# A change to a kernel

A Trainium2 kernel in raw Bass. Each change is traced through the code before it is run; then its result is given, and at the end why.

## The inputs

From the reference program:

~~~python
kernel_name = 'mk_adaln_ffn_d1_seqx_r8_1971d6'
~~~

The reference program's inputs, by name, type and shape:

~~~text
x: float32 [32, 128, 128]
fside_BxS_0: float32 [32, 128]
itok_BxSxS_0_4: int32 [32, 128, 128]
fside_BxSxS_0: float32 [32, 128, 128]
cond_2048: float32 [32, 256]
mask_BxS_ff1: float32 [32, 128]
mask_BxS_ff0: float32 [32, 128]
L0_cond_init_mem: float32 [1, 128]
L0_cond_w_qin: float32 [128, 128]
L0_cond_b_qin: float32 [128]
L0_cond_w_pl: float32 [128, 128]
L0_cond_b_pl: float32 [128]
L0_cond_w_pc: float32 [128, 128]
L0_cond_b_pc: float32 [128]
L0_cond_w_q: float32 [128, 384]
L0_cond_b_q: float32 [128]
L0_cond_w_k: float32 [128, 384]
L0_cond_b_k: float32 [128]
L0_cond_w_v: float32 [128, 384]
L0_cond_b_v: float32 [128]
L0_cond_w_pk: float32 [128, 128]
L0_cond_b_pk: float32 [128]
L0_cond_w_pv: float32 [128, 128]
L0_cond_b_pv: float32 [128]
L0_cond_w_mu: float32 [128, 256]
L0_cond_b_mu: float32 [128]
L0_cond_w_cb: float32 [128, 256]
L0_cond_b_cb: float32 [128]
L0_ffn_in_proj_w: float32 [384, 128]
L0_ffn_in_proj_b: float32 [384]
L0_ffn_out_proj_w: float32 [128, 128]
L0_ffn_out_proj_b: float32 [128]
L0_ffn_ln1_g: float32 [128]
L0_ffn_ln1_b: float32 [128]
L0_ffn_ln2_g: float32 [128]
L0_ffn_ln2_b: float32 [128]
L0_ffn_w_group: float32 [128, 4]
L0_ffn_b_group: float32 [4]
L0_ffn_w_expert: float32 [4, 128, 2]
L0_ffn_b_expert: float32 [4, 2]
L0_ffn_w1: float32 [8, 128, 256]
L0_ffn_b1: float32 [8, 256]
L0_ffn_w2: float32 [8, 256, 128]
L0_ffn_b2: float32 [8, 128]
~~~

## The kernel

This version passes the check below. Parts that the changes do not touch are left out, as marked.

~~~python
from contextlib import ExitStack
import numpy as np
import concourse.bass as bass
from concourse import mybir
F32 = mybir.dt.float32
BF16 = mybir.dt.bfloat16
I32 = mybir.dt.int32
ALU = mybir.AluOpType
ACT = mybir.ActivationFunctionType
AX_X = mybir.AxisListType.X
B, N, D = 32, 128, 128
TOK = B * N
GB = 4
G = B // GB
GT = GB * N
T_ITER = 4
TYPES = 4
ALPHA = 0.2
BIG = float(2.0 ** 53)
NPART = 3
QK = 2 * TYPES
WCOLS = {}
def _columns():
    at = 0
    for name, n in (("bias", 24), ("fside", B), ("qin", D), ("qt", T_ITER * D), ("pk", D), ("pv", D),
                    ("w1t", TYPES), ("w2t", TYPES), ("wk", 3 * D), ("wq", 3 * D), ("v", 3 * D), ("pl", D), ("pc", D),
                    ("mu", 2 * D), ("cb", 2 * D), ("wi", 3 * D), ("wo", D), ("gate", D)):
        WCOLS[name] = (at, at + n)
        at += n
    return at
NW = _columns()
BIAS = {n: i for i, n in enumerate(("qin", "pl", "pc", "q", "k", "mu", "cb", "pk", "pv", "qt0", "qt1", "qt2",
                                    "qt3", "init", "iq", "ik", "ln1g", "ln1b"))}
NW_FIRST = WCOLS["wk"][0]
RCOLS = {"iv": (0, 128), "bo": (128, 256), "ln1g": (256, 384), "ln1b": (384, 512), "ln2g": (512, 640),
         "ln2b": (640, 768), "gate": (768, 780), "bv": (780, 908)}
NR = 908
HEADS = 16
HD = D // HEADS
VW = HD + 1
VWIN = 56
VROW = 192
EXPERTS, FF = 8, 256
GROUPS_E = 4
REGION = TOK + N
ROW = 260
TILES = TOK // N + EXPERTS - 1
SLOTS = TILES + 1
RING = 8
DUMMY = EXPERTS * REGION
W1ROW = FF + FF // 128
FAR = 1 << 20
EPS = 1e-5
CCOLS = {"ident": (0, 128), "ones": (128, 256), "kmask": (256, 260), "qind": (260, 264), "isq": (264, 268),
         "isk": (268, 272), "hmask": (272, 288), "pref": (288, 292), "iota": (292, 300), "base": (300, 308),
         "half": (308, 312), "before": (312, 440), "start": (440, 472), "upto": (472, 536), "tile": (536, 576),
         "regionT": (576, 584)}
NC = 584
WORK = 16000
def shape_constants():
    c = np.zeros((128, NC), np.float32)
    c[:, 0:128] = np.eye(128)
    c[:, 128:256] = 1.0
    for row in range(128):
        b, r = divmod(row, 32)
        part, j = divmod(r, QK)
        if part >= NPART:
            continue
        if j < TYPES:
            c[row, 260 + j] = 1.0
            c[row, 264 + b] = 1.0
        else:
            c[row, 256 + j - TYPES] = 1.0
            c[row, 268 + b] = 1.0
    for p in range(128):
        c[p, 272 + p // HD] = 1.0
    c[:, 288:292] = np.arange(GROUPS_E, 0, -1)
    c[:, 292:300] = np.arange(EXPERTS) - EXPERTS
    c[:, 300:308] = np.arange(EXPERTS) * REGION
    c[:, 308:312] = -0.5
    c[:, 312:440] = np.triu(np.ones((128, 128)), 1)
    c[:, 440:472] = np.arange(32) * N
    c[:, 472:536] = np.tril(np.ones((8, 8))).reshape(-1)
    c[:, 536:576] = np.arange(40)
    c[:, 576:584] = REGION
    return c
def build(nc, x, xT, adj, mask, weights, rowvecs, consts, ids, w1, w2, b2, out):
    sorted_rows = nc.dram_tensor("sorted_rows", (DUMMY + N, ROW), F32, kind="Internal").ap()
    with ExitStack() as ctx:
        def sb(name, shape, dt=F32):
            return ctx.enter_context(nc.sbuf_tensor(name, shape, dt))
        def sem(name):
            return ctx.enter_context(nc.semaphore(name))
# ... lines 94 to 100 left out
        room_v = sb("room_v", [128, 2 * TOK])
        room_w = sb("room_w", [128, WORK])
        penalty = room_p[:, :].bitcast(BF16).rearrange("p (b i m) -> p b i m", b=B, i=TYPES)
        pl_t = room_v[:, 0:TOK]
        adj_s = ctx_t[:, :].bitcast(I32)
        vx = room_v[:, TOK:2 * TOK].rearrange("p (b d) -> p b d", b=B)
        k_m = [room_p[:, :].rearrange("p (h n) -> p h n", h=HEADS),
               room_v[:, :].rearrange("p (h n) -> p h n", h=HEADS)]
        used = {"a": 0, "b": 0, "c": 0}
        rooms = {"a": (room_w, WORK), "b": (room_w, WORK), "c": (room_p, 2 * TOK)}
        def carve(phase, shape, dt=F32):
            n = int(np.prod(shape[1:]))
            words = n if dt != BF16 else n // 2
            room, size = rooms[phase]
            ap = room[:, used[phase]:used[phase] + words]
            used[phase] += words
            assert used[phase] <= size, (phase, used[phase])
            if dt != F32:
                ap = ap.bitcast(dt)
            names = "abcde"[:len(shape) - 1]
            return ap.rearrange(f"p ({' '.join(names)}) -> p {' '.join(names)}", **dict(zip(names, shape[1:])))
        def A(*shape, dt=F32):
            return carve("a", shape, dt)
        def Bf(*shape, dt=F32):
            return carve("b", shape, dt)
        def Cf(*shape, dt=F32):
            return carve("c", shape, dt)
        mask_b = A(128, TOK)
        qkx = A(128, B, T_ITER, QK)
        w_v = A(128, 2, GB, 2, D + QK)
        ck_w2 = A(128, T_ITER * B, TYPES)
        bk_w2 = A(128, T_ITER * B * TYPES)
        key_fold = A(128, 3, T_ITER, B, TYPES)
        kbias = A(128, T_ITER, B, TYPES)
        shared = used["a"]
        w_x = A(128, B, D + TYPES + T_ITER * TYPES)
        used["a"] = shared
        plpc = A(128, 2, GT)
        v_s = A(128, 2, GB, D)
        logit = A(128, GB, N)
        leaky = A(128, GB, N)
        expo = A(128, GB, N)
        prob = A(128, GB, N)
        prob_t = A(128, GB, N)
        msg_s = A(128, GT)
        ctx_raw = A(128, GT)
        t_rhs = sb("t_rhs", [128, TYPES, N], BF16)
        t_lhs = sb("t_lhs", [128, GB, N], BF16)
        q_base = sb("q_base", [128, B])
        elu_z = sb("elu_z", [128, B])
        elu_n = sb("elu_n", [128, B])
        elu_e = sb("elu_e", [128, B])
        elu_s = sb("elu_s", [128, B])
        cmd = sb("cmd", [128, T_ITER, B])
        ck = sb("ck", [128, T_ITER * B])
        cv = sb("cv", [128, T_ITER, B])
        bq_w1 = sb("bq_w1", [128, TYPES])
        query_fold = sb("query_fold", [128, 3, TYPES])
        qbias = sb("qbias", [128, TYPES])
        qk = sb("qk", [128, GB, QK])
        res1 = sb("res1", [128, GB, QK])
        parts = sb("parts", [128, GB, 32], BF16)
        sel_s = sb("sel_s", [128, N], BF16)
        neg_top = sb("neg_top", [128, GB])
        shift = sb("shift", [128, GB])
        total = sb("total", [128, GB])
        inv = sb("inv", [128, GB])
        xc_s = Bf(128, 2, GT)
        q_s = Bf(128, 2, GT)
        k_s = Bf(128, GT)
        v_a = Bf(128, 2, GB, VROW)
        ex = Bf(128, 2, 4, N)
        ex_t = Bf(128, 2, 4, N)
# ... lines 174 to 249 left out
        def W(name, c=0, n=D):
            a = WCOLS[name][0] + c * D
            return w[:, a:a + n]
        def bias(name):
            a = WCOLS["bias"][0] + BIAS[name]
            return w[:, a:a + 1]
        def C(name):
            a, b = CCOLS[name]
            return cst[:, a:b]
        def R(name):
            a, b = RCOLS[name]
            return rowv[:, a:b]
        def bank(name, shape, dt=F32):
            return ctx.enter_context(nc.psum_tensor(name, shape, dt))
        PC = bank("PC", [128, GT])
        V = bank("V", [128, GB, 256])
        T0 = bank("T0", [128, TYPES, N])
        T1 = bank("T1", [128, TYPES, N])
        PT = bank("PT", [128, GB, N])
        M = bank("M", [128, GB, N])
        U = bank("U", [128, GT])
        TB = [T0, T1]
        SEL = PT[:, 0, 0:N // 2].bitcast(BF16)
        SB = [T0, T1]
        PB = [PT, M]
        OB = [PC[:, :].rearrange("p (h d) -> p h d", h=4), U[:, :].rearrange("p (h d) -> p h d", h=4)]
        X0 = V[:, 0:2, :].rearrange("p a c -> p (a c)")
        X1 = V[:, 2:4, :].rearrange("p a c -> p (a c)")
        XT = [T0[:, 0, :], T1[:, 0, :]]
        HT = [PC[:, 0:FF], U[:, 0:FF]]
        YB = [X0[:, 0:D], X1[:, 0:D]]
# ... lines 281 to 299 left out
        def S(name):
            if name not in sems:
                sems[name] = sem(name)
            return sems[name]
        STEPS = T_ITER * G
        UNITS = GB * HEADS // 4
        def groups(eng, body):
            body(0, 0, False, True)
            with eng.Fori(0, (G - 2) // 2) as pair:
                body(2 * pair + 1, 1, True, True)
                body(2 * pair + 2, 0, True, True)
            body(G - 1, 1, True, False)
        def tiles(eng, slot_of):
            for k in range(RING):
                slot_of(k, k)
            with eng.Fori(1, SLOTS // RING) as lap:
                for r in range(RING):
                    slot_of(RING * lap + r, r)
            for k in range(SLOTS, SLOTS + LAST):
                slot_of(k, k % RING)
        def tile_turn(k, r):
            return 2 * (k - r) + 16
        ROUTE = 23
        TOP_LINK, DIFF_LINK, HOT_LINK, SLOT_LINK = 1, 11, 13, 21
        LAST = 6
        def rounds(eng, step):
            with eng.Fori(0, T_ITER - 1) as t:
                for g in range(G):
                    step(t, g, True, True)
            for g in range(G):
                s = (T_ITER - 1) * G + g
                step(T_ITER - 1, g, s + 1 < STEPS, s + 2 < STEPS)
        def after(t, g, k):
            return t + (g + k) // G, (g + k) % G
        def vx_out(copy, eng, read, pair):
            eng.wait_ge(vx_mm, pair + 1)
            bs = slice(2 * pair, 2 * pair + 2)
            vb = V[:, 2 * (pair % 2):2 * (pair % 2) + 2, :]
            copy(vx[:, bs, :], vb[:, :, 0:D])
            copy(qkx[:, bs, :, 0:TYPES], vb[:, :, D:D + TYPES].unsqueeze(2).broadcast_to([128, 2, T_ITER, TYPES]))
            copy(qkx[:, bs, :, TYPES:QK], vb[:, :, D + TYPES:D + TYPES * (1 + T_ITER)]
                 .rearrange("p b (t i) -> p b t i", i=TYPES)).then_inc(read, 1)
        block = ctx.enter_context(nc.Block())
        @block.sync
        def _(sp):
# ... lines 345 to 352 left out
            x_rows = x.rearrange("b n d -> n b d")
            sp.wait_ge(S("u_out"), STEPS + 1)
            sp.dma_start(rows[:, :, D:2 * D], x_rows[:, 0:GB, :]).then_inc(S("in_rows"), 16)
            with sp.Fori(1, G) as g:
# ... lines 357 to 371 left out
            def load_tile(k, r):
                at = sp.value_load(row_i[0:1, bass.ds(k, 1)], min_val=0, max_val=DUMMY)
                sp.dma_start(tile_s[:, r, :], sorted_rows[bass.ds(at, N), :]).then_inc(S(f"in_tile{r}"), 16)
# ... lines 375 to 385 left out
        def _(pool):
# ... lines 387 to 398 left out
            def key_columns(t, g):
                pool.tensor_copy(w_v[:, g % 2, :, :, D + TYPES:D + QK],
                                 key_fold[:, 1:3, bass.ds(t, 1), g * GB:(g + 1) * GB, :]
                                 .rearrange("p c t b i -> p (t b) c i")).then_inc(wv_ready, 1)
# ... lines 403 to 405 left out
            for g in range(G):
                pool.wait_ge(vx_act, g + 1)
                pool.wait_ge(vx_dve, g + 1)
                bs = slice(g * GB, (g + 1) * GB)
                pool.tensor_tensor(vx[:, bs, :], vx[:, bs, :], R("bv").unsqueeze(1).broadcast_to([128, GB, D]), ALU.add)\
                    .then_inc(S("vx_ready"), 1)
            pool.wait_ge(v_done, 1)
            key_columns(0, 2)
            def masked_context(s, t, g):
                pool.wait_ge(S("u_out"), s + 2)
                cols = slice(g * GT, (g + 1) * GT)
                pool.tensor_tensor(ctx_t[:, cols], ctx_raw[:, :], mask_b[:, cols], ALU.mult).then_inc(ctx_done, 1)
            def step(t, g, front, ahead):
                s = t * G + g
                last_round = isinstance(t, int) and t == T_ITER - 1
                if not (last_round and s + 3 >= STEPS):
                    pool.wait_ge(v_done, s + 2)
                    key_columns(*after(t, g, 3))
                if not last_round:
                    masked_context(s, t, g)
            rounds(pool, step)
            pool.wait_ge(ctx_done, STEPS)
            pool.memset(v_a[:, :, :, :], 0.0).then_inc(S("va_zero"), 1)
            pool.wait_ge(S("va_zero"), 1)
# ... lines 430 to 432 left out
            def norm1_power(p):
                pool.wait_ge(S("var_ready"), p + 1)
                pool.tensor_tensor(rstd[:, :], ve[:, :], C("half"), ALU.pow).then_inc(S("rstd_ready"), 1)
            def rows_x1(p):
                pool.wait_ge(S("xn_ready"), p + 1)
                bc = lambda n: R(n).unsqueeze(1).broadcast_to([128, GB, D])
                pool.tensor_tensor(x1_g[:, :, :], xn[:, :, :], bc("ln1g"), ALU.mult).then_inc(S("x1g_ready"), 1)
                pool.wait_ge(S("x1g_ready"), p + 1)
                pool.wait_ge(S("in_rows"), 16 * (p + 1))
                pool.tensor_tensor(rows[:, :, 0:D], x1_g[:, :, :], bc("ln1b"), ALU.add).then_inc(S("row_x1"), 1)
                pool.tensor_copy(rows[:, :, 2 * D + 1:2 * D + 2].bitcast(I32),
                                 id_s[:, bass.ds(p * GB, GB)].unsqueeze(2)).then_inc(S("row_x1"), 1)
            def scatter(p):
                pool.wait_ge(S("route_chain"), p * ROUTE + SLOT_LINK)
                pool.wait_ge(S("row_x1"), 2 * (p + 1)).then_inc(S("passed"), 1)
                for b in range(GB):
                    pool.indirect_dma_start(sorted_rows, bass.IndirectOffsetOnAxis(ap=slot_i[:, b:b + 1], axis=0),
                                            rows[:, b, :], None, bounds_check=DUMMY - 1, oob_is_err=False)\
                        .then_inc(S("scattered"), 16)
            def mask_heads(g, par):
                pool.wait_ge(S("key_ready"), g + 1)
                for h in (4, 5, 6, 7, 12, 13, 14, 15):
                    pool.tensor_tensor(k_m[par][:, h, :], k_s[:, :], C("hmask")[:, h:h + 1].broadcast_to([128, GT]),
                                       ALU.mult).then_inc(S("km_pool"), 1)
            def body(g, par, prev, nxt):
                if prev:
                    norm1_power(g - 1)
                    rows_x1(g - 1)
                if nxt:
                    mask_heads(g + 1, 1 - par)
                if prev:
                    scatter(g - 1)
            mask_heads(0, 0)
            pool.wait_ge(S("u_out"), STEPS + 1)
            pool.memset(pad_row[:, :], 0.0).then_inc(S("pad_ready"), 1)
            pool.wait_ge(S("pad_ready"), 1)
# ... lines 469 to 475 left out
            def slot_of(k, r):
                static = isinstance(k, int)
                if not (static and (k < 3 or k - 3 >= SLOTS)):
                    t, rr = k - 3, (r - 3) % RING
# ... lines 480 to 497 left out
        def _(pe):
# ... lines 499 to 503 left out
            for t in range(T_ITER):
                mm = pe.matmul(M[:, t, 0:B], W("qt", t), q_base[:, :], start=True, stop=True)
            mm.then_inc(cmd_mm, 1)
            pe.wait_ge(cmd_ready, T_ITER)
            cmds = cmd[:, :, :].rearrange("p t b -> p (t b)")
# ... lines 509 to 516 left out
            for c in range(3):
                mm = pe.matmul(U[:, TYPES * c:TYPES * (c + 1)], W("wq", c),
                               w[:, WCOLS["w1t"][0]:WCOLS["w1t"][1]], start=True, stop=True)
            mm.then_inc(qfold_mm, 1)
            pe.wait_ge(in_c, 16)
            pe.wait_ge(ck_ready, 1)
# ... lines 523 to 535 left out
            for b in range(B):
                if b % 2 == 0 and b >= GB:
                    pe.wait_ge(vx_act if b % GB == 0 else vx_dve, b // GB)
                mm = pe.matmul(V[:, b % GB, 0:D + TYPES * (1 + T_ITER)], x_t[:, b * N:(b + 1) * N], w_x[:, b, :],
                               start=True, stop=True)
                if b % 2:
                    mm.then_inc(vx_mm, 1)
            def pc(s, g):
                pe.wait_ge(ctx_done, s + 1)
                pe.wait_ge(plpc_done, s)
                pe.matmul(PC[:, :], W("pc"), ctx_t[:, g * GT:(g + 1) * GT], start=True, stop=True).then_inc(pc_done, 1)
            def v_context(s, g, b):
                pe.wait_ge(wv_ready, s + 1)
                pe.wait_ge(qk_done, s)
                pe.wait_ge(v_evac, s)
                pe.matmul(V[:, b, 0:D + QK], ctx_t[:, g * GT + b * N:g * GT + (b + 1) * N],
                          w_v[:, g % 2, b, 0, :], start=b % 2 == 0, stop=False)
            def v_product(s, g):
                pe.wait_ge(plpc_done, s + 1)
                for b in range(GB):
                    mm = pe.matmul(V[:, b, 0:D + QK], plpc[:, g % 2, b * N:(b + 1) * N],
                                   w_v[:, g % 2, b, 1, :], start=False, stop=b % 2 == 1)
                mm.then_inc(v_done, 1)
            def sel(s):
                pe.wait_ge(parts_done, s + 1)
                if not (isinstance(s, int) and s < 2):
                    pe.wait_ge(pt_evac, s - 1)
                pe.transpose(SEL, parts[:, :, :].rearrange("p b r -> p (b r)"), ident_h[:, :]).then_inc(sel_done, 1)
            def scores(s, g, bs):
                pe.wait_ge(ops_done, s + 1)
                for b in bs:
                    if b == GB // 2:
                        pe.wait_ge(S("lhs_done"), s + 1)
                    pe.wait_ge(red_done, s * GB + max(b - 1, 0))
                    bk = TB[b % 2][:, :, :].rearrange(flat)
                    pe.matmul(bk, ident_h[:, :], penalty[:, g * GB + b, :, :].rearrange("p i m -> p (i m)"),
                              start=True, stop=False)
                    pe.matmul(bk, t_lhs[:, b, :], t_rhs[:, :, :].rearrange("p i m -> p (i m)"),
                              start=False, stop=True).then_inc(t_done, 1)
            def turn(s):
                pe.wait_ge(prob_done, s + 1)
                pe.wait_ge(sel_copied, STEPS if isinstance(s, int) and s + 1 == STEPS else s + 2)
                for b in range(GB):
                    mm = pe.transpose(PT[:, b, :], prob[:, b, :], C("ident"))
                mm.then_inc(pt_done, 1)
            def message(s, g):
                pe.wait_ge(pt_evac, s + 1)
                pe.wait_ge(v_evac, s + 1)
                pe.wait_ge(msg_evac, s + 1)
                for b in range(GB):
                    mm = pe.matmul(M[:, b, :], v_s[:, g % 2, b, :], prob_t[:, b, :], start=True, stop=True)
                mm.then_inc(msg_done, 1)
            def update_context(s, g):
                pe.wait_ge(S("u_out"), s + 1)
                pe.matmul(U[:, :], W("mu", 0), ctx_t[:, g * GT:(g + 1) * GT], start=True, stop=False)
            def update_message(s, g):
                pe.wait_ge(msg_evac, s + 2)
                pe.matmul(U[:, :], W("mu", 1), msg_s[:, :], start=False, stop=True).then_inc(mu_done, 1)
            pe.wait_ge(qbias_ready, 1)
            pe.wait_ge(kbias_ready, 1)
            pc(0, 0)
            pe.wait_ge(S("wv_query"), 2)
            pe.wait_ge(vx_act, B // GB)
            pe.wait_ge(vx_dve, B // GB)
            for b in range(GB):
                v_context(0, 0, b)
            v_product(0, 0)
            pc(1, 1)
            pe.wait_ge(consts_ready, 2)
            sel(0)
            for b in range(GB):
                v_context(1, 1, b)
            v_product(1, 1)
            pe.wait_ge(pl_done, G)
            pe.wait_ge(pen_done, TYPES)
            scores(0, 0, range(GB))
            pe.wait_ge(sel_copied, 1)
            sel(1)
            def step(t, g, front, ahead):
                s, n, m = t * G + g, (g + 1) % G, (g + 2) % G
                if ahead:
                    pc(s + 2, m)
                update_context(s, g)
                if isinstance(t, int) and g == G - 1:
                    query(0, 0)
                    key(0, 0)
                if front:
                    scores(s + 1, n, (0, 1))
                turn(s)
                for h in range(2):
                    if ahead:
                        v_context(s + 2, m, 2 * h)
                        v_context(s + 2, m, 2 * h + 1)
                    if front:
                        scores(s + 1, n, (2 + h,))
                message(s, g)
                if ahead:
                    v_product(s + 2, m)
                if isinstance(t, int) and g == G - 2:
                    pe.wait_ge(qk_done, STEPS)
                    pe.wait_ge(v_evac, STEPS)
                    pe.wait_ge(S("u_out"), STEPS - G + 2)
                    cond(0, 0)
                    cond_rest(0)
                if isinstance(t, int) and g == G - 1:
                    value(0, 0)
                update_message(s, g)
                if ahead:
                    sel(s + 2)
            def cond(g, par):
                pe.matmul(X0, W("cb", 0), x_t[:, bass.ds(g * GT, GT)], start=True, stop=False)
            def cond_rest(g):
                pe.matmul(X0, W("cb", 1), ctx_t[:, bass.ds(g * GT, GT)], start=False, stop=True).then_inc(S("cond_mm"), 1)
            def query(g, par):
                pe.wait_ge(S("cond_ready"), g + 1)
                pe.matmul(X1, W("wi", 0), xc_s[:, par, :], start=True, stop=True).then_inc(S("query_mm"), 1)
            def key(g, par):
                pe.wait_ge(S("cond_ready"), g + 1)
                pe.matmul(X0, W("wi", 1), xc_s[:, par, :], start=True, stop=True).then_inc(S("key_mm"), 1)
            def value(g, par):
                pe.wait_ge(S("key_ready"), g + 1)
                for b in range(GB):
                    mm = pe.matmul(X0[:, b * N:(b + 1) * N], xc_s[:, par, b * N:(b + 1) * N], W("wi", 2),
                                   start=True, stop=True)
                mm.then_inc(S("value_mm"), 1)
            def head_scores(u, g, par, j):
                b, q = divmod(j, 4)
                pe.wait_ge(S("query_ready"), g + 1)
                if b == 0:
                    pe.wait_ge(S("km_dve") if q % 2 == 0 else S("km_pool"), 8 * g + 4 * (q // 2 + 1))
                if not (isinstance(u, int) and u < 2):
                    pe.wait_ge(S("ex_ready"), 4 * (u - 1))
                pe.matmul(SB[j % 2][:, :, :].rearrange(flat), q_s[:, par, b * N:(b + 1) * N],
                          k_m[par][:, 4 * q:4 * q + 4, b * N:(b + 1) * N], start=True, stop=True)\
                    .then_inc(S("scores_mm"), 1)
            def turn_exps(u, j):
                pe.wait_ge(S("ex_ready"), 4 * (u + 1))
                if not (isinstance(u, int) and u < 2):
                    pe.wait_ge(S("ext_ready"), u - 1)
                for h in range(4):
                    mm = pe.transpose(PB[j % 2][:, h, :], ex[:, j % 2, h, :], C("ident"))
                mm.then_inc(S("ext_mm"), 1)
            def weigh(u, g, par, j):
                b, q = divmod(j, 4)
                pe.wait_ge(S("ext_ready"), u + 1)
                pe.wait_ge(S("value_ready"), g + 1)
                if not (isinstance(u, int) and u < 2):
                    pe.wait_ge(S("o_ready"), u - 1)
                for h in range(4):
                    at = VW * (4 * q + h)
                    mm = pe.matmul(OB[j % 2][:, h, 0:VWIN], ex_t[:, j % 2, h, :], v_a[:, par, b, at:at + VWIN],
                                   start=True, stop=True)
                mm.then_inc(S("o_mm"), 1)
            def turn_heads(p):
                pe.wait_ge(S("on_ready"), p + 1)
                for b in range(GB):
                    mm = pe.transpose(X0[:, b * N:(b + 1) * N], o_n[:, b, :], C("ident"))
                mm.then_inc(S("ot_mm"), 1)
            def residual(p, par, b):
                pe.wait_ge(S("ot_ready"), p + 1)
                cols = slice(b * N, (b + 1) * N)
                pe.matmul(X1[:, cols], xc_s[:, par, cols], C("ident"), start=True, stop=False)
                pe.matmul(X1[:, cols], o_t[:, cols], W("wo"), start=False, stop=True).then_inc(S("h_mm"), 1)
            def turn_norm(p):
                pe.wait_ge(S("xn_ready"), p + 1)
                for b in range(GB):
                    mm = pe.transpose(X1[:, b * N:(b + 1) * N], xn[:, b, :], C("ident"))
                mm.then_inc(S("x1t_mm"), 1)
            def gate(p):
                pe.wait_ge(S("x1t_ready"), p + 1)
                for b in range(GB):
                    mm = pe.matmul(X0[:, b * N:b * N + 12], x1_t[:, b * N:(b + 1) * N], W("gate")[:, 0:12],
                                   start=True, stop=True)
                mm.then_inc(S("gate_mm"), 1)
            def rank(p):
                pe.wait_ge(S("route_chain"), p * ROUTE + HOT_LINK)
                pe.matmul(X1[:, 0:GB * EXPERTS], before_h[:, :], oh_h[:, :, :].rearrange("p b e -> p (b e)"),
                          start=True, stop=False)
                for b in range(GB - 1):
                    later = GB - 1 - b
                    pe.matmul(X1[:, (b + 1) * EXPERTS:GB * EXPERTS].rearrange("p (b e) -> p b e", b=later),
                              ones_h[:, :], oh_h[:, b, :].unsqueeze(1).broadcast_to([128, later, EXPERTS]),
                              start=False, stop=False)
                pe.matmul(X1[:, 0:GB * EXPERTS].rearrange("p (b e) -> p b e", b=GB), ones_h[:, :],
                          cs_h[:, :].unsqueeze(1).broadcast_to([128, GB, EXPERTS]), start=False, stop=True)\
                    .then_inc(S("rank_mm"), 1)
            rounds(pe, step)
            pe.wait_ge(S("u_out"), STEPS + 1)
            pe.wait_ge(S("halves_ready"), 2)
            head_scores(0, 0, 0, 0)
# ... lines 726 to 777 left out
            def slot_of(k, r):
                i = r % 2
                static = isinstance(k, int)
                if not (static and k >= SLOTS):
                    pe.wait_ge(S(f"in_tile{r}"), tile_turn(k, r))
# ... lines 783 to 785 left out
                if not (static and (k < 2 or k - 2 >= SLOTS)):
# ... lines 787 to 790 left out
                    for f in range(2):
                        mm = pe.matmul(HT[i][:, f * N:(f + 1) * N], w1_r[:, (r - 2) % 4, f * 128:(f + 1) * 128],
                                       xt_s[:, i, :], start=True, stop=True)
                    mm.then_inc(S("ht_mm"), 1)
                if not (static and (k < 4 or k - 4 >= SLOTS)):
                    e = pe.value_load(exp_i[0:1, bass.ds(k - 4, 1)], min_val=0, max_val=EXPERTS - 1)
# ... lines 797 to 799 left out
                    for f in range(2):
                        mm = pe.matmul(YB[i], ht_s[:, i, f * N:(f + 1) * N], w2_s[:, bass.ds(e * FF + f * D, D)],
                                       start=(f == 0), stop=(f == 1))
                    mm.then_inc(S("y_mm"), 1)
            pe.wait_ge(S("in_experts"), 48)
            pe.wait_ge(S("table_ready"), 2)
            tiles(pe, slot_of)
        @block.vector
        def _(dve):
# ... lines 809 to 820 left out
            def v_columns(batches):
                dve.tensor_copy(w_x[:, batches, 0:D], W("v", 0).unsqueeze(1).broadcast_to([128, B // 2, D]))\
                    .then_inc(wv_const, 1)
# ... lines 824 to 853 left out
            for pair in range(1, B // 2, 2):
                vx_out(dve.tensor_copy, dve, vx_dve, pair)
            dve.wait_ge(vx_act, B // GB)
            dve.wait_ge(vx_dve, B // GB)
            dve.wait_ge(qbias_ready, 1)
            dve.wait_ge(kbias_ready, 1)
            dve.tensor_tensor(qkx[:, :, :, 0:TYPES], qkx[:, :, :, 0:TYPES],
                              qbias[:, :].unsqueeze(1).unsqueeze(1).broadcast_to([128, B, T_ITER, TYPES]), ALU.add)\
                .then_inc(S("qkx_ready"), 1)
            dve.tensor_tensor(qkx[:, :, :, TYPES:QK], qkx[:, :, :, TYPES:QK],
                              kbias[:, :, :, :].rearrange("p t b i -> p b t i"), ALU.add).then_inc(S("qkx_ready"), 1)
            dve.wait_ge(S("qkx_ready"), 2)
            dve.wait_ge(S("vx_ready"), G)
            dve.wait_ge(pl_done, G)
            def pl_times_pc(s, g):
                dve.wait_ge(pc_done, s + 1)
                dve.scalar_tensor_tensor(plpc[:, g % 2, :], PC[:, :], bias("pc"), pl_t[:, g * GT:(g + 1) * GT],
                                         ALU.add, ALU.mult).then_inc(plpc_done, 1)
            def score_columns(s, t, g):
                dve.wait_ge(v_done, s + 1)
                dve.tensor_tensor(qk[:, :, :], V[:, :, D:D + QK],
                                  qkx[:, g * GB:(g + 1) * GB, bass.ds(t, 1), :].rearrange("p b t j -> p (b t) j"),
                                  ALU.add).then_inc(qk_done, 1)
                dve.wait_ge(qk_done, s + 1)
                dve.tensor_copy(parts[:, :, 0:QK], qk[:, :, :]).then_inc(hi_done, 1)
            def score_parts(s):
                dve.wait_ge(hi_done, s + 1)
                dve.tensor_tensor(res1[:, :, :], qk[:, :, :], parts[:, :, 0:QK], ALU.subtract).then_inc(res1_done, 1)
                dve.wait_ge(res1_done, s + 1)
                dve.tensor_copy(parts[:, :, QK:2 * QK], res1[:, :, :]).then_inc(mid_done, 1)
                dve.wait_ge(mid_done, s + 1)
                dve.tensor_tensor(parts[:, :, 2 * QK:3 * QK], res1[:, :, :], parts[:, :, QK:2 * QK], ALU.subtract)\
                    .then_inc(parts_done, 1)
            def v_out(s, g):
                dve.tensor_tensor(v_s[:, g % 2, :, :], V[:, :, 0:D], vx[:, g * GB:(g + 1) * GB, :], ALU.add)\
                    .then_inc(v_evac, 1)
            def score_operands(s):
                dve.wait_ge(sel_done, s + 1)
                if not (isinstance(s, int) and s == 0):
                    dve.wait_ge(S("lhs_done"), s)
                dve.tensor_copy(sel_s[:, :], SEL).then_inc(sel_copied, 1)
                dve.wait_ge(sel_copied, s + 1)
                if not (isinstance(s, int) and s == 0):
                    dve.wait_ge(t_done, s * GB)
                for i in range(TYPES):
                    dve.tensor_scalar(t_rhs[:, i, :], sel_s[:, :], C("kmask")[:, i:i + 1], C("qind")[:, i:i + 1],
                                      ALU.mult, ALU.add)
                for b in range(GB // 2):
                    op = dve.tensor_scalar(t_lhs[:, b, :], sel_s[:, :], C("isq")[:, b:b + 1], C("isk")[:, b:b + 1],
                                           ALU.mult, ALU.add)
                op.then_inc(ops_done, 1)
            def leaky_out(s, h):
                bs = slice(2 * h, 2 * h + 2)
                dve.wait_ge(red_done, s * GB + 2 * h + 2)
                dve.scalar_tensor_tensor(leaky[:, bs, :], logit[:, bs, :], ALPHA, logit[:, bs, :], ALU.mult, ALU.max)\
                    .then_inc(leaky_done, 1)
            def scores_out(s):
                for b in range(GB):
                    dve.wait_ge(t_done, s * GB + b + 1)
                    dve.tensor_reduce(logit[:, b, :], TB[b % 2][:, :, :].rearrange("p i m -> p m i"), AX_X, ALU.max)\
                        .then_inc(red_done, 1)
                leaky_out(s, 0)
                dve.wait_ge(red_done, (s + 1) * GB)
                dve.tensor_reduce(neg_top[:, :], logit[:, :, :], AX_X, ALU.max, negate=True).then_inc(top_done, 1)
                leaky_out(s, 1)
                dve.wait_ge(top_done, s + 1)
                dve.scalar_tensor_tensor(shift[:, :], neg_top[:, :], ALPHA, neg_top[:, :], ALU.mult, ALU.min)\
                    .then_inc(shift_done, 1)
            def inverse(s):
                dve.wait_ge(exp_done, (s + 1) * GB)
                dve.reciprocal(inv[:, :], total[:, :]).then_inc(inv_done, 1)
            pl_times_pc(0, 0)
            score_columns(0, 0, 0)
            v_out(0, 0)
            score_parts(0)
            pl_times_pc(1, 1)
            score_operands(0)
            score_columns(1, 0, 1)
            v_out(1, 1)
            score_parts(1)
            scores_out(0)
            inverse(0)
            score_operands(1)
            def step(t, g, front, ahead):
                s = t * G + g
                tn, n = after(t, g, 2)
                if ahead:
                    pl_times_pc(s + 2, n)
                if front:
                    scores_out(s + 1)
                if ahead:
                    score_columns(s + 2, tn, n)
                    v_out(s + 2, n)
                    score_parts(s + 2)
                if front:
                    inverse(s + 1)
                if ahead:
                    score_operands(s + 2)
            def mask_heads(g, par, heads):
                dve.wait_ge(S("key_ready"), g + 1)
                for h in heads:
                    dve.tensor_scalar(k_m[par][:, h, :], k_s[:, :], C("hmask")[:, h:h + 1], None, ALU.mult)\
                        .then_inc(S("km_dve"), 1)
            def value_out(g, par):
                dve.wait_ge(S("value_mm"), g + 1)
                dve.wait_ge(S("va_ones"), 2)
                dst = v_a[:, par, :, 0:HEADS * VW].rearrange("p b (h c) -> p b h c", c=VW)
                for b in range(GB):
                    op = dve.tensor_tensor(dst[:, b, :, 0:HD],
                                           X0[:, b * N:(b + 1) * N].rearrange("p (h c) -> p h c", c=HD),
                                           R("iv").rearrange("p (h c) -> p h c", c=HD), ALU.add)
                op.then_inc(S("value_ready"), 1)
            def row_tops(u, j):
                i = j % 2
                dve.wait_ge(S("scores_mm"), u + 1)
                if not (isinstance(u, int) and u < 2):
                    dve.wait_ge(S("ex_ready"), 4 * (u - 1))
                dve.tensor_reduce(neg_head[:, i, :], SB[i][:, :, :], AX_X, ALU.max, negate=True)\
                    .then_inc(S("top_ready"), 1)
            def sums_out(u, par, j):
                b, q = divmod(j, 4)
                dve.wait_ge(S("o_mm"), u + 1)
                dve.tensor_copy(o_a[:, par, b * HEADS + 4 * q:b * HEADS + 4 * q + 4, :], OB[j % 2][:, :, 0:VW])\
                    .then_inc(S("o_ready"), 1)
            def heads_out(p, par):
                dve.wait_ge(S("o_ready"), (p + 1) * UNITS)
                dve.reciprocal(rden[:, :], o_a[:, par, :, HD]).then_inc(S("rden_ready"), 1)
                dve.wait_ge(S("rden_ready"), p + 1)
                dve.tensor_tensor(o_n[:, :, :].rearrange("p b (h c) -> p (b h) c", c=HD), o_a[:, par, :, 0:HD],
                                  rden[:, :].unsqueeze(2).broadcast_to([128, GB * HEADS, HD]), ALU.mult)\
                    .then_inc(S("on_ready"), 1)
            def residual_out(p):
                dve.wait_ge(S("h_mm"), (p + 1) * GB)
                dve.tensor_tensor(h_s[:, :, :], X1.rearrange("p (b d) -> p b d", b=GB),
                                  R("bo").unsqueeze(1).broadcast_to([128, GB, D]), ALU.add).then_inc(S("h_ready"), 1)
            def norm1_stats(p):
                dve.wait_ge(S("h_ready"), p + 1)
                for b in range(GB):
                    op = dve.bn_stats(stats[:, b, :], h_s[:, b, :])
                op.then_inc(S("stats_ready"), 1)
            def norm1_variance(p):
                dve.wait_ge(S("stats_ready"), p + 1).then_inc(S("passed"), 1)
                for b in range(GB):
                    op = dve.bn_aggr(mv[:, b, :], stats[:, b, :])
                op.then_inc(S("mv_ready"), 1)
                dve.wait_ge(S("mv_ready"), p + 1)
                dve.tensor_scalar(ve[:, :], mv[:, :, 1], EPS, None, ALU.add).then_inc(S("var_ready"), 1)
            def norm1_out(p):
                dve.wait_ge(S("rstd_ready"), p + 1)
                for b in range(GB):
                    op = dve.tensor_scalar(xn[:, b, :], h_s[:, b, :], mv[:, b, 0:1], rstd[:, b:b + 1],
                                           ALU.subtract, ALU.mult)
                op.then_inc(S("xn_ready"), 1)
# ... lines 1007 to 1070 left out
            dve.tensor_copy(before_h[:, :], C("before")).then_inc(S("halves_ready"), 1)
# ... lines 1072 to 1077 left out
            value_out(0, 0)
            dve.wait_ge(S("u_out"), STEPS + 1)
            row_tops(0, 0)
            row_tops(1, 1)
# ... lines 1082 to 1106 left out
            ROUTE_SLOTS = {10: range(0, 5), 11: range(5, 10), 12: range(10, 13), 13: (), 14: range(13, 19),
# ... lines 1108 to 1118 left out
            def then(ins):
                done[0] += 1
                ins.then_inc(S("table_chain"), 1)
                dve.wait_ge(S("table_chain"), done[0])
# ... lines 1123 to 1145 left out
            def slot_of(k, r):
                static = isinstance(k, int)
                last, i, ri = k - LAST, r % 2, (r - LAST) % 4
                fresh, qi, qq = k - 4, (r - 4) % 4, (r - 4) % RING
# ... lines 1150 to 1183 left out
        def _(act):
# ... lines 1185 to 1209 left out
            def probabilities_out(s):
                act.wait_ge(pt_done, s + 1)
                act.activation(prob_t[:, :, :], PT[:, :, :], ACT.Copy).then_inc(pt_evac, 1)
            def message_out(s, t, g):
                act.wait_ge(msg_done, s + 1)
                for b in range(GB):
                    scale = cv[:, bass.ds(t, 1), g * GB + b:g * GB + b + 1].rearrange("p t b -> p (t b)")
                    op = act.activation(msg_s[:, b * N:(b + 1) * N], M[:, b, :], ACT.Copy, scale=scale)
                op.then_inc(msg_evac, 1)
            def exps(s):
                if not (isinstance(s, int) and s == 0):
                    act.wait_ge(prob_done, s)
                act.wait_ge(shift_done, s + 1)
                for b in range(GB):
                    act.wait_ge(leaky_done, 2 * s + b // 2 + 1)
                    act.activation(expo[:, b, :], leaky[:, b, :], ACT.Exp, bias=shift[:, b:b + 1],
                                   accum_out=total[:, b:b + 1]).then_inc(exp_done, 1)
            def probabilities(s):
                act.wait_ge(inv_done, s + 1)
                if not (isinstance(s, int) and s == 0):
                    act.wait_ge(pt_done, s)
                for b in range(GB):
                    op = act.activation(prob[:, b, :], expo[:, b, :], ACT.Copy, scale=inv[:, b:b + 1])
                op.then_inc(prob_done, 1)
            def left_operands(s):
                act.wait_ge(sel_copied, s + 1)
                if not (isinstance(s, int) and s == 0):
                    act.wait_ge(t_done, s * GB)
                for b in range(GB // 2, GB):
                    op = act.activation(t_lhs[:, b, :], sel_s[:, :], ACT.Identity, scale=C("isq")[:, b:b + 1],
                                        bias=C("isk")[:, b:b + 1])
                op.then_inc(S("lhs_done"), 1)
            def context(s, t, g):
                if isinstance(t, int) and t == T_ITER - 1:
                    act.wait_ge(mu_done, s + 1)
                    act.activation(ctx_t[:, g * GT:(g + 1) * GT], U[:, :], ACT.Identity, bias=bias("mu"))\
                        .then_inc(S("u_out"), 1)
                else:
                    act.wait_ge(ctx_done, G + s)
                    act.wait_ge(mu_done, s + 1)
                    act.activation(ctx_raw[:, :], U[:, :], ACT.Identity, bias=bias("mu")).then_inc(S("u_out"), 1)
            act.wait_ge(cv_ready, 1)
            left_operands(0)
            exps(0)
            left_operands(1)
            probabilities(0)
            def step(t, g, front, ahead):
                s = t * G + g
                probabilities_out(s)
                message_out(s, t, g)
                if isinstance(t, int) and g == G - 2:
                    cond_out(0, 0)
                if front:
                    exps(s + 1)
                context(s, t, g)
                if front:
                    probabilities(s + 1)
                if ahead:
                    left_operands(s + 2)
                if isinstance(t, int) and g == G - 2:
                    query_out(0, 0)
                    key_out(0, 0)
            def cond_out(g, par):
                act.wait_ge(S("cond_mm"), g + 1)
                act.activation(xc_s[:, par, :], X0, ACT.Identity, bias=bias("cb")).then_inc(S("cond_ready"), 1)
            def query_out(g, par):
                act.wait_ge(S("query_mm"), g + 1)
                act.activation(q_s[:, par, :], X1, ACT.Identity, scale=float(HD) ** -0.5, bias=iq_s[:, :]).then_inc(S("query_ready"), 1)
            def key_out(g, par):
                act.wait_ge(S("key_mm"), g + 1)
                act.activation(k_s[:, :], X0, ACT.Identity, bias=bias("ik")).then_inc(S("key_ready"), 1)
            def exponentials(u, j):
                i = j % 2
                act.wait_ge(S("top_ready"), u + 1)
                if not (isinstance(u, int) and u < 2):
                    act.wait_ge(S("ext_mm"), u - 1)
                for h in range(4):
                    act.activation(ex[:, i, h, :], SB[i][:, h, :], ACT.Exp, bias=neg_head[:, i, h:h + 1])\
                        .then_inc(S("ex_ready"), 1)
            def turned_out(u, j):
                i = j % 2
                act.wait_ge(S("ext_mm"), u + 1)
                if not (isinstance(u, int) and u < 2):
                    act.wait_ge(S("o_mm"), u - 1)
                act.activation(ex_t[:, i, :, :], PB[i][:, :, :], ACT.Copy).then_inc(S("ext_ready"), 1)
            def heads_turned(p):
                act.wait_ge(S("ot_mm"), p + 1)
                act.activation(o_t[:, :], X0, ACT.Copy).then_inc(S("ot_ready"), 1)
            def norm1_turned(p):
                act.wait_ge(S("x1t_mm"), p + 1)
                act.activation(x1_t[:, :], X1, ACT.Identity, scale=bias("ln1g"), bias=bias("ln1b"))\
                    .then_inc(S("x1t_ready"), 1)
            def gate_exps(p):
                act.wait_ge(S("route_chain"), p * ROUTE + DIFF_LINK)
                act.activation(eg[:, :, :], dg[:, :, :], ACT.Exp).then_inc(S("gate_exps"), 1)
                act.activation(ee[:, :], nd[:, :], ACT.Exp).then_inc(S("gate_exps"), 1)
            act.activation(iq_s[:, :], bias("iq"), ACT.Copy, scale=float(HD) ** -0.5).then_inc(S("iq_ready"), 1)
            act.wait_ge(S("iq_ready"), 1)
            rounds(act, step)
            act.wait_ge(S("u_out"), STEPS + 1)
            exponentials(0, 0)
            exponentials(1, 1)
# ... lines 1312 to 1341 left out
            def slot_of(k, r):
                static = isinstance(k, int)
                if not (static and k >= SLOTS):
                    e = act.value_load(exp_i[0:1, bass.ds(k, 1)], min_val=0, max_val=EXPERTS - 1)
# ... lines 1346 to 1368 left out
def kernel(**inputs):
    import concourse.bacc as bacc
    from concourse.bass_utils import run_bass_kernel_spmd
    a = {k: np.asarray(v) for k, v in inputs.items()}
    nc = bacc.Bacc("TRN2", target_bir_lowering=False, num_devices=1)
    arrays = layouts(a)
    aps = {n: nc.dram_tensor(n, v.shape, mybir.dt.from_np(v.dtype), kind="ExternalInput").ap()
           for n, v in arrays.items()}
    aps["out"] = nc.dram_tensor("out", (TOK, D), F32, kind="ExternalOutput").ap()
    build(nc, **aps)
    r = run_bass_kernel_spmd(nc, [arrays], core_ids=[0])
    return r.results[0]["out"].reshape(B, N, D)
def layouts(a):
# ... lines 1382 to 1384 left out
    def chunks(m):
        return m.reshape(m.shape[0], -1, 128).transpose(2, 1, 0).reshape(128, -1)
    cols = np.zeros((128, 24), np.float32)
    for n, v in (("qin", c["b_qin"]), ("pl", c["b_pl"]), ("pc", c["b_pc"]), ("q", c["b_q"]), ("k", c["b_k"]),
                 ("mu", c["b_mu"]), ("cb", c["b_cb"]), ("pk", c["b_pk"]), ("pv", c["b_pv"]), ("qt0", bqt[0]),
                 ("qt1", bqt[1]), ("qt2", bqt[2]), ("qt3", bqt[3]), ("init", c["init_mem"][0]),
# ... lines 1391 to 1396 left out
    pieces = {"qin": c["w_qin"].T, "pk": c["w_pk"].T, "pv": c["w_pv"].T,
              "qt": qt[:T_ITER].transpose(2, 0, 1).reshape(128, -1), "wq": c["w_q"], "wk": c["w_k"],
              "fside": a["fside_BxS_0"].T, "w1t": wes[:TYPES, :D].T, "w2t": wes[:TYPES, D:].T,
              "pl": c["w_pl"].T, "pc": c["w_pc"].T, "v": chunks(c["w_v"]), "mu": chunks(c["w_mu"]),
              "cb": chunks(c["w_cb"]), "wi": f["in_proj_w"].T, "wo": f["out_proj_w"].T, "gate": gates, "bias": cols}
    rowvecs = np.concatenate([f["in_proj_b"][2 * D:], f["out_proj_b"], f["ln1_g"], f["ln1_b"], f["ln2_g"],
# ... lines 1403 to 1416 left out
~~~

## The check

Each version is built for the chip and then run in the instruction-level simulator with its race detector on. The run must end, and the outputs must be finite and agree with the reference within bounds. A version can fail by a data race, a semaphore race, a deadlock, NaN or inf, wrong values, a read of memory that it has not written, or a refusal by the build. The simulator fills memory that was never written with NaN and refuses most reads of bytes that still belong to an earlier tile.

## Change 1, to the kernel above

~~~diff
--- before.py
+++ after.py
@@ -611,37 +611,37 @@
             scores(0, 0, range(GB))
             pe.wait_ge(sel_copied, 1)
             sel(1)
+            pc(2, 2)
             def step(t, g, front, ahead):
                 s, n, m = t * G + g, (g + 1) % G, (g + 2) % G
-                if ahead:
-                    pc(s + 2, m)
-                update_context(s, g)
-                if isinstance(t, int) and g == G - 1:
+                last_round = isinstance(t, int)
+                if last_round and g == G - 1:
                     query(0, 0)
                     key(0, 0)
                 if front:
                     scores(s + 1, n, (0, 1))
                 turn(s)
-                for h in range(2):
-                    if ahead:
-                        v_context(s + 2, m, 2 * h)
-                        v_context(s + 2, m, 2 * h + 1)
-                    if front:
-                        scores(s + 1, n, (2 + h,))
+                if front:
+                    scores(s + 1, n, (2, 3))
+                if ahead:
+                    for b in range(GB):
+                        v_context(s + 2, m, b)
+                    v_product(s + 2, m)
                 message(s, g)
+                if not (last_round and s + 3 >= STEPS):
+                    pc(s + 3, (g + 3) % G)
                 if ahead:
-                    v_product(s + 2, m)
-                if isinstance(t, int) and g == G - 2:
+                    sel(s + 2)
+                update_context(s, g)
+                if last_round and g == G - 2:
                     pe.wait_ge(qk_done, STEPS)
                     pe.wait_ge(v_evac, STEPS)
                     pe.wait_ge(S("u_out"), STEPS - G + 2)
                     cond(0, 0)
                     cond_rest(0)
-                if isinstance(t, int) and g == G - 1:
+                if last_round and g == G - 1:
                     value(0, 0)
                 update_message(s, g)
-                if ahead:
-                    sel(s + 2)
             def cond(g, par):
                 pe.matmul(X0, W("cb", 0), x_t[:, bass.ds(g * GT, GT)], start=True, stop=False)
             def cond_rest(g):
@@ -934,21 +934,22 @@
             scores_out(0)
             inverse(0)
             score_operands(1)
+            pl_times_pc(2, 2)
             def step(t, g, front, ahead):
                 s = t * G + g
                 tn, n = after(t, g, 2)
-                if ahead:
-                    pl_times_pc(s + 2, n)
                 if front:
                     scores_out(s + 1)
                 if ahead:
                     score_columns(s + 2, tn, n)
+                    score_parts(s + 2)
                     v_out(s + 2, n)
-                    score_parts(s + 2)
                 if front:
                     inverse(s + 1)
                 if ahead:
                     score_operands(s + 2)
+                if not (isinstance(t, int) and s + 3 >= STEPS):
+                    pl_times_pc(s + 3, (g + 3) % G)
             def mask_heads(g, par, heads):
                 dve.wait_ge(S("key_ready"), g + 1)
                 for h in heads:
~~~

### Trace

1. Hunks in order.
 - PE prologue: `pc(2, 2)` is added after `sel(1)`. It touches the PC bank, ctx_t, ctx_done, plpc_done and pc_done.
 - PE step: `pc(s + 2, m)` leaves the top. `update_context(s, g)` moves from the top to after `sel(s + 2)` (U bank, u_out).
 - PE step: scores for b = 2, 3 run together (T0, T1). All four `v_context` calls and `v_product(s + 2, m)` now stand before `message(s, g)` (V banks, w_v, plpc, v_s, M bank, v_done).
 - PE step: `pc(s + 3, ...)` follows message. `sel(s + 2)` moves ahead of `update_message` (PT bank).
 - DVE prologue: `pl_times_pc(2, 2)` is added.
 - DVE step: `pl_times_pc` moves to the end with index s+3. `score_parts(s + 2)` now precedes `v_out(s + 2, n)` (parts, res1, v_s, V banks).

2. Counts for pc and plpc. STEPS = 32 and G = 8. PE issues pc 0, 1, 2 in the prologue, then s+3 for s = 0..28, which gives 32. DVE uses the same guard and also makes 32. In the Fori rounds the last trip is s = 23, issuing pc(26), group 2. In the last round s = 28 issues pc(31), and 29, 30, 31 issue none. The counts agree.

3. Does pc(s+3) read ctx_t before its masked write? It waits `ctx_done, s + 4`. `masked_context(k)` brings ctx_done to G + k + 1, taking the initial G that ACT's `ctx_done, G + s` also relies on (the initial increments are in left-out lines). So s+4 covers k = s-5, exactly the previous round's write of group (g+3)%8. For s = 8 this is pc(11), group 3, needing ctx_done 12 and therefore k = 3. Closed.

4. Can `pl_times_pc(s + 3)` overwrite plpc while it is read? It writes slot (s+3)%2, last read by `v_product(s + 1)`. It waits `pc_done, s + 4`. pc(s+3) is issued after v_product(s+1) and v_product(s+2), and the Trainium skill's TensorE page says matmuls start and complete in program order. For s = 0, pl_times_pc(3) writes slot 1, and v_product(1) is complete by pc_done 4. In the prologue, pl_times_pc(2) writes slot 0 after pc(2), which follows v_product(0). The PC bank itself is guarded by `plpc_done, s` inside pc. Closed.

5. Does the new order deadlock?
 - PE step s needs ops_done s+2 and sel_copied s+2 from DVE's score_operands(s+1), in DVE step s-1. That sits behind inverse(s), which needs exps(s), in ACT step s-1 after message_out(s-1). message(s-1) was issued in PE step s-1.
 - v_product(s+2) needs plpc_done s+3 from the end of DVE step s-1. That needs pc_done s+3, issued in PE step s-1.
 - sel(s+2) needs parts_done s+3, which DVE reaches before inverse(s+1). Its inputs, t_done for s+1 and v_done s+3, are already issued by PE.
 - update_context(s) needs u_out s+1, from ACT's context(s-1).
 - At s = 0 the same waits are met by the prologue: sel_copied 2 from score_operands(1), plpc_done 3 from pl_times_pc(2).
 No cycle appears.

6. V banks. `v_context` keeps `start=b % 2 == 0`. V[:, 0:2] is one bank and V[:, 2:4] the other. b = 0 clears the bits of the first bank, b = 1 finds them clear and overwrites, and v_product then adds. b = 2 and 3 act likewise. Reuse for s+2 waits `qk_done` and `v_evac` at s+2, so both DVE readers of V for s+1 are complete. Moving `v_out` behind score_parts only delays v_evac. Closed.

7. Is PT safe with sel moved? sel(s+2) waits `pt_evac, s + 1`, so ACT has read the turned probabilities of s. turn(s+1) waits `sel_copied, s + 3`, or STEPS at the last step. Closed. For T0 and T1, scores b = 2 and b = 3 wait red_done (s+1)*4 + 1 and + 2, releasing T0 and T1 respectively. Closed.

8. v_s. It has two slots: `v_s[:, g % 2, :, :]`. message(s) reads slot s%2 on PE; v_out(s+2) writes slot (s+2)%2, the same one, on DVE. What holds that write back? v_out contains no wait. DVE step s before it has scores_out(s+1) (t_done, red_done, top_done), score_columns(s+2) with `dve.wait_ge(v_done, s + 1)` evaluated as v_done ≥ s+3, its qk_done, and score_parts(s+2) with hi_done, res1_done and mid_done. All except t_done and v_done are DVE's own counts.
 In the removed order, message(s) came before v_product(s+2), so v_done ≥ s+3 proved the message matmuls complete. In the new order v_product(s+2) precedes message(s), so that proof is gone.

9. Run s = 0. PE issues scores(1), v_context(2), v_product(2) → v_done = 3, then message(0), which must still wait `pt_evac, 1` and `msg_evac, 1`, and then reads v_s[:, 0]. DVE, once t_done reaches 8 and v_done 3, runs score_columns(2), score_parts(2), then v_out(2), writing v_s[:, 0]. message(0) waits `v_evac, 1`, a lower bound which v_out(0) already met, and nothing makes DVE wait for msg_done. pc(3) and sel(2) do stand after message(0), but DVE waits on them only in score_operands(2) and pl_times_pc(3), after v_out. inverse(1) depends on exps(1), behind ACT's message_out(0), but it too follows v_out. The write and read are unordered. At s = 8 v_out(10) meets message(8), and at s = 29 v_out(31) meets message(29), in the same way.

10. Does the score_parts move add spacing by dependency? Its inputs are DVE-only and do not involve message, so it adds delay alone. The other message operand, prob_t, is safe: probabilities_out(s+1) needs turn(s+1), after message(s) on PE.

11. The tail. At g = G-1, query and key wait cond_ready and write V after v_evac reached STEPS in the previous step. ACT's query_out stands after context(STEPS-2), whose mu_done comes from PE step G-2. xc_s overlays mask_b, whose last read is counted in ctx_done = 32, awaited by pc(31) at s = 28, before cond. Closed.

12. Forecast: the pc, PT, V and U moves stay ordered. v_s loses its only ordering between PE's read in message(s) and DVE's write in v_out(s+2), from the first step. The missing edge exists on every schedule, so the race detector should report it first. Wrong values from overwritten v_s would be only a timing-dependent consequence.

Verdict before the run: it fails with a data race (chance of passing: 4 in 100).

### Result

The version failed with a data race.

~~~text
RaceCondition: Single-core race (core 0)
WRITE(room_w) without proper synchronization with prior op READ(room_w) which is PE instruction #105, but this WRITE is only synchronized with PE instructions through #104.
Prior Instruction I-1267 :  PE Matmult wait:S[msg_evac]>=R[PE_tmp_1213] out=[dt.float32@M_set:[[512, 128], [1, 128]]] in=[dt.float32@room_w_set+14464:[[16000, 128], [1, 128]], dt.float32@room_w_set+11392:[[16000, 128], [1, 128]]] start_tensor_calc=True stop_tensor_calc=True tile_size=(128, 128) tile_position=(0, 0) 
Current Instruction I-4387 : DVE TensorTensor out=[dt.float32@room_w_set+11392:[[16000, 128], [1, 512]]] in=[dt.float32@V_set:[[1024, 128], [256, 4], [1, 128]], dt.float32@room_v_set+5120:[[8192, 128], [1, 512]]] op=AluOpType.add  update:S[v_evac]++1
~~~

## Trying a fix

Steps 8 and 9 found this. I-1267 is a `message` matmul reading v_s at room_w+11392, PE #105. I-4387 is `v_out` writing there, ordered only through #104. The repair tried here supplies that edge: a `msg_done` wait in `v_out` keeps the new PE order.

~~~diff
--- before.py
+++ after.py
@@ -886,4 +886,6 @@
                     .then_inc(parts_done, 1)
             def v_out(s, g):
+                if not (isinstance(s, int) and s < 2):
+                    dve.wait_ge(msg_done, s - 1)
                 dve.tensor_tensor(v_s[:, g % 2, :, :], V[:, :, 0:D], vx[:, g * GB:(g + 1) * GB, :], ALU.add)\
                     .then_inc(v_evac, 1)
~~~

`v_out(s + 2)` now waits for `msg_done` s+1, so every matmul of `message(s)` has read its slot. The new risk is a cycle, but `message(s)` needs only `pt_evac` s+1, `v_evac` s+1 and `msg_evac` s+1, and the PE work before it needs DVE counts reached before this wait. The counts fit both loop forms. A hidden race elsewhere, perhaps in left-out lines, remains the smaller risk. Chance of passing: 90 in 100.

The patched version passed the check.

The pass confirms that no race or deadlock remains in the simulator; the patched version was not run on a chip. The `msg_done` wait cures the fault with exactly the missing edge. It gives up the overlap of `v_out(s + 2)` with `message(s)`, while `score_columns` and `score_parts` may still overlap it. Putting `message` back before `v_product` would also mend it, at the cost of that part of the change.

## Why change 1 failed

The rule is that a buffer slot may be rewritten only when its last read is ordered before the write; between two engines that takes a wait that proves the read finished. Here `v_out` had no such wait once `v_product(s + 2)` stood ahead of `message(s)`: the message puts the read at PE #105 and orders the write only through #104. Before the change, message stood first, and in-order TensorE completion made the v_done count prove its reads finished. The Trainium skill's architecture page calls unsynchronised engine access a real hazard, so a chip could multiply overwritten values (not run).

The trace in hindsight. The forecast was right, and steps 8 and 9 decided it. Step 3 rested on left-out initial ctx_done increments, inferred from ACT's `ctx_done, G + s`. The later pairs that step 9 named, v_out(10) with message(8) and v_out(31) with message(29), were not reported separately, and the same wait covers them. The patched version keeps the new PE and DVE order and leaves ACT as it was, so its clean run supports the closures of steps 3, 4, 6, 7, 10 and 11 in the simulator. For step 5 it shows no deadlock even with the added DVE wait.

To carry over. When an instruction that raises a semaphore is moved ahead of an older reader on the same in-order queue, check whether that semaphore was the only proof that the reader had finished with a buffer that another engine rewrites. If it was, wait on a count that the reader or later compute on its queue raises at completion, or add slots for the new distance.
